# A change to a kernel

A Trainium2 kernel in raw Bass. Each change is traced through the code before it is run; then its result is given, and at the end why.

## The inputs

From the reference program:

~~~python
kernel_name = 'mk_prb_d1_jaxref_r8_3d9be5'
~~~

The reference program's inputs, by name, type and shape:

~~~text
L0_attn_x: float32 [16, 256, 128]
L0_attn_Wq: float32 [8, 8]
L0_attn_Wk: float32 [8, 8]
L0_attn_Wv: float32 [8, 8]
L0_ffn_gate_w: float32 [128, 16]
L0_ffn_gate_b: float32 [16]
L0_ffn_w1: float32 [16, 128, 176]
L0_ffn_b1: float32 [16, 176]
L0_ffn_w3: float32 [16, 128, 176]
L0_ffn_b3: float32 [16, 176]
L0_ffn_w2: float32 [16, 176, 128]
L0_ffn_b2: float32 [16, 128]
L0_ffn_sw1: float32 [128, 352]
L0_ffn_sb1: float32 [352]
L0_ffn_sw3: float32 [128, 352]
L0_ffn_sb3: float32 [352]
L0_ffn_sw2: float32 [352, 128]
L0_ffn_sb2: float32 [128]
~~~

## The kernel

This version passes the check below.

~~~python
import concourse.bass as bass
from concourse import mybir
from contextlib import ExitStack
ALU = mybir.AluOpType
ACT = mybir.ActivationFunctionType
AX = mybir.AxisListType
F32 = mybir.dt.float32
F32R = mybir.dt.float32r
BF16 = mybir.dt.bfloat16
I32 = mybir.dt.int32
U32 = mybir.dt.uint32
P = 128
C, T = 16, 256
N = C * T
NT = N // P
GT = 4
NG = NT // GT
GW = GT * P
NQ = NG // 2
QT = 2 * GT
NPOOL = 1
HT = NT // 2
H, D = 16, 8
NE, F = 16, 176
FH = F // 2
F2 = 2 * F
SF = 352
SCH = [(0, 128), (128, 128), (256, 96)]
NB = len(SCH)
CT = C // (NG // 2)
NS = (2 * N + NE * (P - 1)) // P
UN = 12
HELD = 4
ROW = P + 2
CL, NC = 2, NT // 2
YL = 8
EARLY = ((2, 3), (5, 6))
EG = 7
G_BANK = (4, 7)
EPS = 1e-5
BIG = 3.0e38
WQ = NE * F2 // NQ
NBIAS = NE * F2 + P
TQ = P // NE
K_ID, K_BLK, K_U, K_ONE = 0, 128, 256, 384
K_REV = 512
K_TILE = K_REV + NE
K_TOK = K_TILE + NS
K_TOK2 = K_TOK + NT
K_PAD = K_TOK2 + NT
KW = K_PAD + NS
NY = 2 * N + NS * P
class Chain:
    def __init__(self, eng, sem):
        self.eng, self.sem, self.base, self.n = eng, sem, 0, 0
    def did(self, ins):
        ins.then_inc(self.sem, 1)
        self.n += 1
    def sync(self, ins=None):
        if ins is not None:
            self.did(ins)
        self.eng.wait_ge(self.sem, self.base + self.n)
    def turn(self, start, it, per):
        self.base, self.n = start + it * per, 0
    def after(self, total):
        self.base, self.n = 0, total
def build(nc, d):
    ctx = ExitStack()
    with ctx:
        def sb(name, shape, dt=F32):
            return ctx.enter_context(nc.sbuf_tensor(name, shape, dt))
        def sem(name):
            return ctx.enter_context(nc.semaphore(name))
        xslot = nc.dram_tensor("xslot", (NS * P, ROW), F32).ap()
        ydram = nc.dram_tensor("ydram", (NY, P), F32).ap()
        vdram = nc.dram_tensor("vdram", (1, C * P), F32).ap()
        bdram = nc.dram_tensor("bdram", (3, NBIAS), BF16).ap()
        kc = sb("kc", [P, KW])
        lbf = sb("lbf", [P, P], BF16)
        obf = sb("obf", [P, P], BF16)
        sel = sb("sel", [P, P], BF16)
        X = sb("X", [P, NT, P])
        XR = sb("XR", [P, NT, ROW])
        xnT = sb("xnT", [P, N])
        prod = sb("prod", [P, 2, GW])
        st = sb("st", [P, NT, 6])
        mv = sb("mv", [P, NT, 2])
        rstd = sb("rstd", [P, NT])
        eps = sb("eps", [P, 2])
        xsum = sb("xsum", [P, C])
        wbd = sb("wbd", [P, 3, P])
        cwc = wbd[:, 0, :]
        mbd = sb("mbd", [P, P])
        gw = sb("gw", [P, NE])
        gb = sb("gb", [P, NE])
        sw1 = sb("sw1", [P, SF])
        sw3 = sb("sw3", [P, SF])
        sw2 = sb("sw2", [P, NB, P])
        sbc = sb("sbc", [P, NB, 2])
        fw = sb("fw", [P, NS * ROW])
        fill = fw[:, :].rearrange("p (s r) -> p s r", r=ROW)
        w13 = fw[:, 0:NE * F2]
        w2 = fw[0:FH, NE * F2:NE * (F2 + 2 * P)]
        braw = sb("braw", [P, NBIAS // P])
        bres = sb("bres", [P, NBIAS // P])
        bprt = sb("bprt", [P, 3, NBIAS // P], BF16)
        w13h = sb("w13h", [P, NE * F2], F32R)
        w13l = sb("w13l", [P, NE * F2], F32R)
        rxh = sb("rxh", [P, 2, P], F32R)
        rxl = sb("rxl", [P, 2, P], F32R)
        bsh = sb("bsh", [P, P], BF16)
        bspw = XR[:].rearrange("p t r -> p (t r)")[:, 0:NE * F2 // 2]
        bsp = bspw.bitcast(BF16)
        b2m = sb("b2m", [P, TQ, P])
        cwT = sb("cwT", [P, NT // TQ, P])
        sc = sb("sc", [P, NT * H])
        sd = sb("sd", [P, C, 2 * H])
        pr = sb("pr", [P, C, 2 * H])
        alt = sb("alt", [P, NT, 2])
        mbf = sb("mbf", [P, NE, NT], BF16)
        cum = sb("cum", [P, NE, NT], BF16)
        gate = sb("gate", [P, 8, NT * NE])
        lg, ex, lg2, m1, m2, eq, slot = (gate[:, k].rearrange("p (t e) -> p t e", e=NE) for k in range(7))
        cwd = lg
        keep = gate[:, 7].rearrange("p (e t) -> p e t", t=NT)
        Vb = gate[:, 0:4].rearrange("p k w -> p (k w)").rearrange("p (c e) -> p c e", c=C)
        sm = sb("sm", [P, 8, NT])
        se = sb("se", [P, 8, NE])
        ntl = sb("ntl", [P, NE], I32)
        idx = sb("idx", [P, 2, NT], I32)
        emf = sb("emf", [1, NS])
        emi = sb("emi", [1, NS], I32)
        sS = sb("sS", [P, 2, NB, GW])
        sG = sb("sG", [P, 2, NB, GW])
        ecmp = prod[0:1].rearrange("p b w -> p (b w)").bitcast(BF16)[:, 0:NS * NE].rearrange("p (s e) -> p s e", e=NE)
        vS = sb("vS", [C, P])
        yl = XR[:].rearrange("p t r -> p (t r)")[:, 0:YL * 2 * CL * P].rearrange("p (b t k e) -> p b t k e", b=YL, k=2, e=P)
        ob = sS[:].rearrange("p b c w -> p (b c w)")[:, 0:YL * CL * P].rearrange("p (b w) -> p b w", b=YL)
        RX = fw[:, 0:UN * ROW].rearrange("p (u r) -> p u r", r=ROW)
        at = prod[:].rearrange("p b (k e) -> p (b k) e", e=P).rearrange("p (k b) e -> p k b e", b=2)
        prod_w = prod[:].rearrange("p b w -> p (b w)")
        sg = prod_w[:, 2 * P:2 * P + 2 * F].rearrange("p (b w) -> p b w", b=2)
        ra = prod_w[:, 2 * P + 2 * F:2 * P + 4 * F].rearrange("p (b w) -> p b w", b=2)
        Wk = fw[:, UN * ROW:UN * ROW + (UN + 4) * P]
        yb = Wk[:, 0:UN * P].rearrange("p (u e) -> p u e", e=P)
        raT = Wk[0:FH, UN * P:(UN + 4) * P].rearrange("p (b w) -> p b w", b=2)
        PS = ctx.enter_context(nc.psum_tensor("PS", [P, 8, 512], F32))
        MX, MX2, R1, R2, SUM, CW1, CW2 = range(7)
        NEX, TLF, PIN, BAS, OFF = range(5)
        ident = kc[:, K_ID:K_ID + P]
        rev_b = kc[:, K_REV:K_REV + NE].rearrange("p (a e) -> p a e", a=1).to_broadcast([P, HT, NE])
        def over_e(col):
            return col.rearrange("p (t a) -> p t a", a=1).to_broadcast([P, HT, NE])
        def norm_tiles(g, mine):
            cut = (g + 1) * GT - (NPOOL if g >= 2 else 0)
            return range(cut, (g + 1) * GT) if mine else range(g * GT, cut)
        l_x = [sem(f"l_x{g}") for g in range(NG // 2)]
        l_kc, l_gate, l_ws, l_sh, l_w13, l_w2, l_b = (sem(n) for n in ("l_kc", "l_gate", "l_ws", "l_sh", "l_w13", "l_w2", "l_b"))
        cd, ca, cp = sem("cd"), sem("ca"), sem("cp")
        k_bf, k_wbd, k_mbd, k_bprt, k_keep, k_eps = (sem(n) for n in ("k_bf", "k_wbd", "k_mbd", "k_bprt", "k_keep", "k_eps"))
        d_bst, d_bld, d_fill, d_vs, d_vb = (sem(n) for n in ("d_bst", "d_bld", "d_fill", "d_vs", "d_vb"))
        s_var, s_std, s_rs, s_xn, s_xp, s_tp, s_xt = (sem(n) for n in ("s_var", "s_std", "s_rs", "s_xn", "s_xp", "s_tp", "s_xt"))
        s_gl, s_y, s_pr = (sem(n) for n in ("s_gl", "s_y", "s_pr"))
        s_lg, s_dl, s_ds, s_exg, s_exa, s_v, s_vs = (sem(n) for n in ("s_lg", "s_dl", "s_ds", "s_exg", "s_exa", "s_v", "s_vs"))
        s_cum, s_tot, s_rk, s_em, s_idx, s_cw = (sem(n) for n in ("s_cum", "s_tot", "s_rk", "s_em", "s_idx", "s_cw"))
        s_up, s_sg, s_si, s_sm, s_z, s_za = (sem(n) for n in ("s_up", "s_sg", "s_si", "s_sm", "s_z", "s_za"))
        s_at, s_ax = sem("s_at"), sem("s_ax")
        l_b2, k_sel, k_xz, s_cwd, s_ct, s_cT, s_cc = (sem(n) for n in ("l_b2", "k_sel", "k_xz", "s_cwd", "s_ct", "s_cT", "s_cc"))
        d_sc = [[sem(f"d_sc{k}{h}") for h in range(2)] for k in range(2)]
        d_rx = [sem(f"d_rx{u}") for u in range(UN)]
        d_y = [sem(f"d_y{u}") for u in range(UN)]
        r_tp, r_xh, r_xl, r_up, r_sg, r_a, r_at, r_att, r_dn, r_y = (
            sem(n) for n in ("r_tp", "r_xh", "r_xl", "r_up", "r_sg", "r_a", "r_at", "r_att", "r_dn", "r_y"))
        d_yl = [sem(f"d_yl{b}") for b in range(YL)]
        d_o = [sem(f"d_o{b}") for b in range(YL)]
        p_gate = sem("p_gate")
        s_wh, s_wl = sem("s_wh"), sem("s_wl")
        s_f1, s_f2 = sem("s_f1"), sem("s_f2")
        x_v = d["x"].rearrange("(t p) e -> p t e", p=P)
        out_v = d["out"].rearrange("(t p) e -> p t e", p=P)
        y_v = ydram[0:2 * N, :].rearrange("(p t k) e -> p t k e", t=NT, k=2)
        xs_v = xslot.rearrange("(s p) r -> s p r", p=P)
        def j_turn(j, u, ahead):
            return loop_it[0] + (u + ahead) // UN
        loop_it = [None]
        def steps(eng, run, top=None):
            turns = (NS - 4) // UN
            for j in range(-1, 3 + UN):
                run(j, j, True)
            with eng.Fori(1, turns) as it:
                loop_it[0] = it
                if top:
                    top(it)
                for u in range(3, 3 + UN):
                    run(it * UN + u, u, False)
            for j in range(3 + turns * UN, NS + 4):
                run(j, j, True)
        def has(j, fixed):
            return not fixed or 0 <= j < NS
        block = ctx.enter_context(nc.Block())
        @block.sync
        def _(sp):
            def load_x(g):
                two = slice(g * QT, (g + 1) * QT)
                sp.dma_start(X[:, two, :], x_v[:, two, :]).then_inc(l_x[g], 16)
            load_x(0)
            sp.dma_start(kc[:], d["kc"]).then_inc(l_kc, 16)
            sp.dma_start(gw[:], d["gate_w"]).then_inc(l_gate, 16)
            sp.dma_start(gb[:], d["gate_b"].to_broadcast([P, NE])).then_inc(l_gate, 16)
            load_x(1)
            sp.dma_start(wbd[:].rearrange("p a b -> p (a b)"), d["wqk"]).then_inc(l_ws, 16)
            load_x(2)
            load_x(3)
            sp.dma_start(sw1[:], d["sw1"]).then_inc(l_sh, 16)
            sp.dma_start(sw3[:], d["sw3"]).then_inc(l_sh, 16)
            sp.dma_start(sw2[:, 0:2, :], d["sw2"][0:256, :].rearrange("(c p) n -> p c n", p=P)).then_inc(l_sh, 16)
            sp.dma_start(sw2[0:96, 2, :], d["sw2"][256:SF, :]).then_inc(l_sh, 16)
            sp.dma_start(sbc[:, 0:2, :], d["sb_a"]).then_inc(l_sh, 16)
            sp.dma_start(sbc[0:96, 2:3, :], d["sb_b"]).then_inc(l_sh, 16)
            sp.dma_start(braw[:], d["biases"]).then_inc(l_b, 16)
            sp.dma_start(b2m[:].rearrange("p t n -> p (t n)"), d["b2m"]).then_inc(l_b2, 16)
            sp.wait_ge(k_bprt, 1)
            for k in range(3):
                sp.dma_start(bdram[k].rearrange("(p w) -> p w", p=P), bprt[:, k, :]).then_inc(d_bst, 16)
            sp.wait_ge(d_bst, 48)
            sp.wait_ge(k_sel, 3)
            sp.dma_start(bsh[0:3, :], bdram[:, NBIAS - P:NBIAS]).then_inc(d_bld, 16)
            sp.wait_ge(d_fill, 16)
            sp.dma_start(w13, d["w13"]).then_inc(l_w13, 16)
            sp.dma_start(w2, d["w2"]).then_inc(l_w2, 16)
            sp.wait_ge(s_vs, 1)
            sp.dma_start(vdram.rearrange("a (c e) -> (a c) e", c=C), vS[:]).then_inc(d_vs, 16)
            sp.wait_ge(d_vs, 16)
            sp.wait_ge(s_idx, 4)
            sp.wait_ge(s_ct, 1)
            sp.dma_start(Vb.rearrange("p c e -> p (c e)"), vdram.to_broadcast([P, C * P])).then_inc(d_vb, 16)
            for k in range(2):
                for h in range(2):
                    sp.wait_ge(d_sc[k][h], 16 * (NT // 2))
            def load(j, u, used):
                if used is not None:
                    sp.wait_ge(d_y[u], 16 * used)
                sp.dma_start(RX[:, u, :], xs_v[j]).then_inc(d_rx[u], 16)
            sp.wait_ge(s_wl, NQ)
            for u in range(UN):
                load(u, u, None)
                if u == 0:
                    sp.wait_ge(k_xz, 1)
                    sp.dma_start(bsp[0:3, :], bdram[:, 0:NBIAS - P]).then_inc(d_bld, 16)
            with sp.Fori(1, NS // UN) as it:
                for u in range(UN):
                    load(it * UN + u, u, it)
            for j in range(NS - NS % UN, NS):
                load(j, j % UN, j // UN)
            for u in range(UN):
                sp.wait_ge(d_y[u], 16 * ((NS - u + UN - 1) // UN))
            def fetch(g, b):
                sp.dma_start(yl[:, b], y_v[:, bass.ds(g * CL, CL), :, :]).then_inc(d_yl[b], 16)
            for b in range(YL):
                fetch(b, b)
            with sp.Fori(0, NC // YL - 1) as it:
                for b in range(YL):
                    sp.wait_ge(s_f2, it * YL + b + 1)
                    fetch(it * YL + YL + b, b)
            for b in range(YL):
                sp.wait_ge(d_o[b], 16 * (NC // YL))
        @block.gpsimd
        def _(pool):
            ch = Chain(pool, cp)
            def gate():
                pool.sem_inc(p_gate, 1)
            pool.memset(keep, 1.0)
            pool.memset(bsh[:], 0.0).then_inc(k_sel, 1)
            pool.memset(sel[:], 0.0).then_inc(k_sel, 1)
            pool.wait_ge(k_sel, 2)
            pool.memset(sel[0:3, :], 1.0).then_inc(k_sel, 1)
            ch.did(pool.memset(fw[:, :], 0.0))
            pool.wait_ge(l_kc, 16)
            ch.sync()
            ch.did(pool.tensor_copy(fill[:, :, P:P + 1].bitcast(I32),
                                    kc[:, K_PAD:K_PAD + NS].bitcast(I32).rearrange("p (s a) -> p s a", a=1)))
            ch.did(pool.tensor_copy(XR[:, :, P:P + 1].bitcast(I32),
                                    kc[:, K_TOK:K_TOK + NT].bitcast(I32).rearrange("p (s a) -> p s a", a=1)))
            ch.sync()
            pool.dma_start(xslot.rearrange("(p s) r -> p (s r)", p=P),
                           fw[:, :]).then_inc(d_fill, 16)
            ch.did(pool.tensor_copy(alt[:, :, 0:1].bitcast(I32),
                                    kc[:, K_TOK2:K_TOK2 + NT].bitcast(I32).rearrange("p (s a) -> p s a", a=1)))
            def norm(g):
                if norm_tiles(g, 1):
                    pool.wait_ge(s_rs, g // 2 + 1)
                    for t in norm_tiles(g, 1):
                        ins = pool.tensor_scalar(XR[:, t, 0:P], X[:, t, :], mv[:, t, 0:1], rstd[:, t:t + 1],
                                                 ALU.subtract, ALU.mult)
                    ins.then_inc(s_xp, 1)
            for g in range(NG):
                norm(g)
            ch.sync(pool.memset(keep[:, :, 0:1], 0.0))
            pool.sem_inc(k_keep, 1)
            pool.wait_ge(l_b, 16)
            ch.sync(pool.tensor_copy(bprt[:, 0, :], braw[:]))
            ch.sync(pool.tensor_tensor(bres[:], braw[:], bprt[:, 0, :], ALU.subtract))
            ch.sync(pool.tensor_copy(bprt[:, 1, :], bres[:]))
            ch.sync(pool.tensor_tensor(bres[:], bres[:], bprt[:, 1, :], ALU.subtract))
            pool.tensor_copy(bprt[:, 2, :], bres[:]).then_inc(k_bprt, 1)
            pool.wait_ge(d_fill, 16)
            for k in range(2):
                for h in range(2):
                    half = slice(h * NT // 2, (h + 1) * NT // 2)
                    pool.wait_ge(s_idx, 2 * k + h + 1)
                    pool.wait_ge(s_cw, 2 * h + k + 1)
                    if k == 1:
                        pool.wait_ge(d_sc[0][h], 16 * (NT // 2))
                        ch.sync(pool.tensor_copy(XR[:, half, P:ROW], alt[:, half, :]))
                    for t in range(half.start, half.stop):
                        pool.indirect_dma_start(xslot, bass.IndirectOffsetOnAxis(ap=idx[:, k, t:t + 1], axis=0),
                                                XR[:, t, :], None).then_inc(d_sc[k][h], 16)
            for k in range(2):
                for h in range(2):
                    pool.wait_ge(d_sc[k][h], 16 * (NT // 2))
            pool.wait_ge(s_pr, NG)
            pool.memset(bspw, 0.0).then_inc(k_xz, 1)
            def run(j, u, fixed):
                if has(j - 3, fixed):
                    v = (u - 3) % UN
                    pool.wait_ge(r_y, j - 2)
                    gate()
                    pool.indirect_dma_start(ydram, bass.IndirectOffsetOnAxis(ap=RX[:, v, P:P + 1].bitcast(I32), axis=0),
                                            yb[:, v, :], None).then_inc(d_y[v], 16)
            steps(pool, run)
        @block.vector
        def _(dve):
            ch = Chain(dve, cd)
            def stats(q):
                dve.wait_ge(l_x[q], 16)
                for t in range(q * QT, (q + 1) * QT):
                    ins = dve.bn_stats(st[:, t, :], X[:, t, :])
                ch.sync(ins)
                for t in range(q * QT, (q + 1) * QT):
                    ins = dve.bn_aggr(mv[:, t, :], st[:, t, :])
                ins.then_inc(s_var, 1)
            def invert(q):
                dve.wait_ge(s_std, q + 1)
                v = rstd[:, q * QT:(q + 1) * QT]
                dve.reciprocal(v, v).then_inc(s_rs, 1)
            def norm(g):
                dve.wait_ge(s_rs, g // 2 + 1)
                for t in norm_tiles(g, 0):
                    ins = dve.tensor_scalar(XR[:, t, 0:P], X[:, t, :], mv[:, t, 0:1], rstd[:, t:t + 1],
                                            ALU.subtract, ALU.mult)
                ins.then_inc(s_xn, 1)
            def pick(half, logits, mx, r, m):
                ch.sync(dve.tensor_reduce(sm[:, mx, half], logits[:, half], AX.X, ALU.max))
                ch.sync(dve.tensor_tensor(eq[:, half], logits[:, half], over_e(sm[:, mx, half]), ALU.is_equal))
                ch.sync(dve.tensor_tensor(eq[:, half], eq[:, half], rev_b, ALU.mult))
                ch.sync(dve.tensor_reduce(sm[:, r, half], eq[:, half], AX.X, ALU.max))
                ch.sync(dve.tensor_tensor(m[:, half], over_e(sm[:, r, half]), rev_b, ALU.is_equal))
            def choose(h):
                half = slice(h * HT, (h + 1) * HT)
                dve.wait_ge(l_gate, 32)
                dve.wait_ge(s_gl, (h + 1) * NG // 2)
                ch.sync(dve.tensor_tensor(lg[:, half], PS[:, G_BANK[h], 0:HT * NE].rearrange("p (t e) -> p t e", e=NE),
                                          gb[:].rearrange("p (a e) -> p a e", a=1).to_broadcast([P, HT, NE]), ALU.add))
                pick(half, lg, MX, R1, m1)
                dve.tensor_tensor(ex[:, half], lg[:, half], over_e(sm[:, MX, half]), ALU.subtract).then_inc(s_dl, 1)
                ch.sync(dve.scalar_tensor_tensor(out=lg2[:, half].rearrange("p t e -> p (t e)"),
                                                 in0=m1[:, half].rearrange("p t e -> p (t e)"), scalar=-BIG,
                                                 in1=lg[:, half].rearrange("p t e -> p (t e)"), op0=ALU.mult, op1=ALU.add))
                pick(half, lg2, MX2, R2, m2)
                ch.did(dve.tensor_tensor(mbf[:].rearrange("p e t -> p t e")[:, half], m1[:, half], m2[:, half], ALU.add))
            def weigh(h):
                half = slice(h * HT, (h + 1) * HT)
                dve.wait_ge(s_exg, h + 1)
                ch.did(dve.tensor_reduce(sm[:, SUM, half], ex[:, half], AX.X, ALU.add))
                ch.sync(dve.tensor_tensor(eq[:, half], ex[:, half], m2[:, half], ALU.mult))
                ch.did(dve.tensor_reduce(sm[:, CW2, half], eq[:, half], AX.X, ALU.add))
                ch.sync(dve.reciprocal(sm[:, CW1, half], sm[:, SUM, half]))
                dve.tensor_copy(XR[:, half, P + 1:P + 2], sm[:, CW1, half].rearrange("p (t a) -> p t a", a=1)).then_inc(s_cw, 1)
                dve.tensor_tensor(alt[:, half, 1:2], sm[:, CW2, half].rearrange("p (t a) -> p t a", a=1),
                                  sm[:, CW1, half].rearrange("p (t a) -> p t a", a=1), ALU.mult).then_inc(s_cw, 1)
            def dense(h):
                half = slice(h * HT, (h + 1) * HT)
                ch.sync(dve.tensor_tensor(cwd[:, half], ex[:, half], m2[:, half], ALU.mult))
                ch.sync(dve.tensor_tensor(cwd[:, half], cwd[:, half], m1[:, half], ALU.add))
                dve.tensor_tensor(cwd[:, half], cwd[:, half], over_e(sm[:, CW1, half]), ALU.mult).then_inc(s_cwd, 1)
            dve.memset(eps[:], EPS).then_inc(k_eps, 1)
            stats(0)
            invert(0)
            norm(0)
            norm(1)
            stats(1)
            invert(1)
            norm(2)
            stats(2)
            norm(3)
            invert(2)
            dve.wait_ge(l_ws, 16)
            dve.wait_ge(l_kc, 16)
            stats(3)
            dve.tensor_tensor(wbd[:], wbd[:], kc[:, K_BLK:K_BLK + P].rearrange("p (a b) -> p a b", a=1)
                              .to_broadcast([P, 3, P]), ALU.mult).then_inc(k_wbd, 1)
            dve.tensor_copy(lbf[:], kc[:, K_U:K_U + P])
            dve.tensor_copy(obf[:], kc[:, K_ONE:K_ONE + P]).then_inc(k_bf, 1)
            norm(4)
            norm(5)
            invert(3)
            norm(6)
            norm(7)
            choose(0)
            weigh(0)
            choose(1)
            ch.sync()
            dve.wait_ge(k_keep, 1)
            dve.tensor_tensor_scan(cum[:].rearrange("p e t -> p (e t)"), keep.rearrange("p e t -> p (e t)"),
                                   mbf[:].rearrange("p e t -> p (e t)"), 0.0, ALU.mult, ALU.add).then_inc(s_cum, 1)
            dve.wait_ge(s_tot, 1)
            ch.sync(dve.tensor_scalar(ntl[:], PS[:, 7, 0:NE], 127.0, None, ALU.add))
            ch.sync(dve.tensor_scalar(ntl[:], ntl[:], 7, None, ALU.arith_shift_right))
            ch.sync(dve.tensor_copy(se[:, TLF, :], ntl[:]))
            ch.sync(dve.tensor_tensor_scan(se[:, PIN, :], kc[:, K_ONE:K_ONE + NE], se[:, TLF, :], 0.0, ALU.mult, ALU.add))
            ch.sync(dve.tensor_tensor(se[:, BAS, :], se[:, PIN, :], se[:, TLF, :], ALU.subtract))
            ch.sync(dve.tensor_scalar(se[:, OFF, :], se[:, BAS, :], float(P), None, ALU.mult))
            dve.wait_ge(s_rk, 1)
            def place(h):
                half = slice(h * HT, (h + 1) * HT)
                ch.sync(dve.tensor_tensor(slot[:, half], PS[:, 4, :].rearrange("p (e t) -> p t e", e=NE)[:, half],
                                          se[:, OFF:OFF + 1, :].to_broadcast([P, HT, NE]), ALU.add))
            def index(k, h):
                half = slice(h * HT, (h + 1) * HT)
                m, r = ((m1, R1), (m2, R2))[k]
                ch.sync(dve.tensor_tensor(eq[:, half], slot[:, half], m[:, half], ALU.mult))
                ch.sync(dve.tensor_reduce(sm[:, r, half], eq[:, half], AX.X, ALU.add))
                dve.tensor_copy(idx[:, k, half], sm[:, r, half]).then_inc(s_idx, 1)
            for h in range(2):
                place(h)
                index(0, h)
            weigh(1)
            for h in range(2):
                dense(h)
            def gated(g, b):
                for c, (_, m) in enumerate(SCH):
                    if isinstance(g, int) and g < 2:
                        dve.wait_ge(s_si, g * NB + c + 1)
                    else:
                        dve.wait_ge(s_sg, 2 * (g * NB + c) + 2)
                    dve.tensor_tensor(sS[0:m, b, c, :], sS[0:m, b, c, :], sG[0:m, b, c, :], ALU.mult).then_inc(s_sm, 1)
            def add_z(g, b):
                dve.wait_ge(s_z, g + 1)
                v = X[:, bass.ds(g * GT, GT), :].rearrange("p t e -> p (t e)")
                dve.tensor_tensor(v, PS[:, 4 + b, :], v, ALU.add).then_inc(s_za, 1)
            def attend(part):
                for k in range(CT):
                    c = part * CT + k
                    prv = pr[:, bass.ds(c, 1), :].rearrange("p a (b h) -> p (a b) h", b=2).rearrange(
                        "p b (h a) -> p b h a", a=1).to_broadcast([P, 2, H, D])
                    vbv = Vb[:, bass.ds(c, 1), :].rearrange("p a (h e) -> p a h e", h=H).to_broadcast([P, 2, H, D])
                    ins = dve.tensor_tensor(at[:, k].rearrange("p b (h e) -> p b h e", h=H), prv, vbv, ALU.mult)
                ins.then_inc(s_at, 1)
                dve.wait_ge(s_at, part + 1)
                xv = X[:, bass.ds(part * CT * 2, CT * 2), :].rearrange("p t e -> p (t e)")
                dve.tensor_tensor(xv, xv, at[:].rearrange("p k b e -> p (k b e)"), ALU.add).then_inc(s_ax, 1)
            def score(g):
                dve.wait_ge(s_y, g + 1)
                dve.tensor_tensor(prod[:, g % 2, :].rearrange("p (t e) -> p t e", t=GT),
                                  PS[:, 6 + g % 2, :].rearrange("p (t e) -> p t e", t=GT),
                                  XR[:, g * GT:(g + 1) * GT, 0:P], ALU.mult).then_inc(s_pr, 1)
                dve.wait_ge(s_pr, g + 1)
                ch.did(dve.tensor_reduce(sc[:, g * GT * H:(g + 1) * GT * H],
                                         prod[:, g % 2, :].rearrange("p (r d) -> p r d", d=D), AX.X, ALU.add))
            gated(0, 0)
            score(0)
            score(1)
            gated(1, 1)
            for h in range(2):
                index(1, h)
            for g in range(2, NG):
                score(g)
            ch.sync()
            ch.sync(dve.tensor_tensor(
                ecmp, kc[0:1, K_TILE:K_TILE + NS].rearrange("p (s a) -> p s a", a=1).to_broadcast([1, NS, NE]),
                se[0:1, PIN:PIN + 1, :].to_broadcast([1, NS, NE]), ALU.is_ge))
            ch.sync(dve.tensor_reduce(emf[:], ecmp, AX.X, ALU.add))
            dve.tensor_scalar(emi[:], emf[:], float(NE - 1), None, ALU.min).then_inc(s_em, 1)
            for g in (0, 1):
                add_z(g, g)
            for g in (2, 3):
                gated(g, g % 2)
                for q in (2 * g - 4, 2 * g - 3):
                    dve.wait_ge(s_wh, q + 1)
                    cols = slice(q * WQ, (q + 1) * WQ)
                    dve.tensor_tensor(w13l[:, cols], w13[:, cols], w13h[:, cols].bitcast(F32), ALU.subtract).then_inc(s_wl, 1)
            ch.sync()
            sc_v = sc[:].rearrange("p (c r) -> p c r", c=C)
            mxa = se[:, 6:8, :].rearrange("p a e -> p (a e)")
            ch.sync(dve.tensor_reduce(mxa, sc_v.rearrange("p c r -> p r c"), AX.X, ALU.max))
            dve.tensor_tensor(sd[:], sc_v, mxa.rearrange("p (a r) -> p a r", a=1).to_broadcast([P, C, 2 * H]),
                              ALU.subtract).then_inc(s_ds, 1)
            for g in (2, 3):
                add_z(g, g % 2)
            dve.wait_ge(s_exa, 1)
            asum = se[:, 6:8, :].rearrange("p a e -> p (a e)")
            ch.sync(dve.tensor_reduce(asum, pr[:].rearrange("p c r -> p r c"), AX.X, ALU.add))
            ch.sync(dve.reciprocal(asum, asum))
            ch.sync(dve.tensor_tensor(pr[:], pr[:], asum.rearrange("p (a r) -> p a r", a=1).to_broadcast([P, C, 2 * H]), ALU.mult))
            dve.wait_ge(d_vb, 16)
            dve.wait_ge(s_za, 4)
            attend(0)
            dve.wait_ge(s_ax, 1)
            attend(1)
            dve.wait_ge(s_ax, 2)
            with dve.Fori(2, NG // 2) as it:
                for b in range(2):
                    gated(it * 2 + b, b)
                attend(it)
                dve.wait_ge(s_ax, it + 1)
                for b in range(2):
                    add_z(it * 2 + b, b)
            def run(j, u, fixed):
                if has(j + 1, fixed):
                    b = (u + 1) % 2
                    dve.wait_ge(r_xh, j + 2)
                    dve.tensor_tensor(rxl[:, b, :], PS[:, b, 0:P], rxh[:, b, :].bitcast(F32), ALU.subtract).then_inc(r_xl, 1)
                if has(j, fixed):
                    b = u % 2
                    dve.wait_ge(r_sg, j + 1)
                    dve.wait_ge(r_at, max(j - 1, 0) if fixed else j - 1)
                    dve.tensor_tensor(ra[:, b, :], sg[:, b, :], PS[:, 2 + b, F:F2], ALU.mult).then_inc(r_a, 1)
                if has(j - 2, fixed):
                    b, v = u % 2, (u - 2) % UN
                    dve.wait_ge(r_dn, j - 1)
                    if not fixed:
                        dve.wait_ge(d_y[v], j_turn(j, u, -2) * 16)
                    elif j - 2 >= UN:
                        dve.wait_ge(d_y[v], 16 * ((j - 2) // UN))
                    dve.tensor_scalar(yb[:, v, :], PS[:, 6 + b, 0:P], RX[:, v, P + 1:P + 2], None, ALU.mult).then_inc(r_y, 1)
            steps(dve, run)
            def close(g, b, it, first):
                dve.wait_ge(d_yl[b], it * 16 + 16)
                if not first:
                    dve.wait_ge(d_o[b], it * 16)
                o = ob[:, b].rearrange("p (t e) -> p t e", t=CL)
                dve.tensor_tensor(o, yl[:, b, :, 0, :], X[:, bass.ds(g * CL, CL), :], ALU.add).then_inc(s_f1, 1)
                dve.wait_ge(s_f1, g + 1)
                dve.tensor_tensor(o, o, yl[:, b, :, 1, :], ALU.add).then_inc(s_f2, 1)
            for b in range(YL):
                close(b, b, 0, True)
            with dve.Fori(1, NC // YL) as it:
                for b in range(YL):
                    close(it * YL + b, b, it, False)
        @block.scalar
        def _(act):
            def deviation(q):
                act.wait_ge(s_var, q + 1)
                act.activation(rstd[:, q * QT:(q + 1) * QT], mv[:, q * QT:(q + 1) * QT, 1], ACT.Sqrt,
                               bias=eps[:, 0:1]).then_inc(s_std, 1)
            def early(n):
                g, c = n // NB, n % NB
                m = SCH[c][1]
                act.wait_ge(s_up, n + 1)
                act.activation(sS[0:m, g, c, :], PS[0:m, EARLY[n % 2][0], :], ACT.Identity, bias=sbc[0:m, c, 0:1]).then_inc(s_sg, 1)
                act.activation(sG[0:m, g, c, :], PS[0:m, EARLY[n % 2][1], :], ACT.Identity, bias=sbc[0:m, c, 1:2]).then_inc(s_sg, 1)
            def silus(g):
                for c, (_, m) in enumerate(SCH):
                    act.wait_ge(s_sg, 2 * (g * NB + c) + 2)
                    act.activation(sS[0:m, g, c, :], sS[0:m, g, c, :], ACT.Silu).then_inc(s_si, 1)
            def shifted_exp(h):
                act.wait_ge(s_dl, h + 1)
                v = ex[:, h * HT:(h + 1) * HT, :].rearrange("p t e -> p (t e)")
                act.activation(v, v, ACT.Exp).then_inc(s_exg, 1)
            act.wait_ge(k_eps, 1)
            act.activation(eps[:, 1:2], eps[:, 0:1], ACT.Sqrt)
            deviation(0)
            for g in range(NG):
                if g == 1:
                    deviation(1)
                    deviation(2)
                if g == 3:
                    deviation(3)
                act.wait_ge(s_tp, g + 1)
                for k in range(2):
                    act.activation(xnT[:, g * GW + k * T:g * GW + (k + 1) * T], PS[:, g % 2, k * T:(k + 1) * T],
                                   ACT.Copy, accum_out=xsum[:, 2 * g + k:2 * g + k + 1]).then_inc(s_xt, 1)
                if g == 2:
                    act.wait_ge(l_sh, 96)
                if g == 6:
                    shifted_exp(0)
                if g >= EG + 2:
                    early(g - EG - 2)
            def gates(g, b, c):
                m = SCH[c][1]
                k = (c + b) % 2
                act.wait_ge(s_up, g * NB + c + 1)
                act.activation(sS[0:m, b, c, :], PS[0:m, k, :], ACT.Silu, bias=sbc[0:m, c, 0:1]).then_inc(s_sg, 1)
                act.activation(sG[0:m, b, c, :], PS[0:m, 2 + k, :], ACT.Identity, bias=sbc[0:m, c, 1:2]).then_inc(s_sg, 1)
            for n in range(max(NG - 2 - EG, 0), 2):
                early(n)
            act.wait_ge(k_mbd, 1)
            act.activation(mbd[:], PS[:, 0, 0:P], ACT.Copy).then_inc(k_mbd, 1)
            act.wait_ge(s_v, 1)
            act.activation(vS[:], PS[0:C, 1, 0:P], ACT.Copy).then_inc(s_vs, 1)
            shifted_exp(1)
            for n in range(2, 2 * NB):
                early(n)
                if n == NB:
                    silus(0)
            silus(1)
            act.wait_ge(s_ct, 1)
            act.activation(cwT[:].rearrange("p q n -> p (q n)"), PS[:, 1, :], ACT.Copy).then_inc(s_cT, 1)
            act.wait_ge(l_w13, 16)
            for q in range(NQ):
                act.activation(w13h[:, q * WQ:(q + 1) * WQ], w13[:, q * WQ:(q + 1) * WQ], ACT.Copy).then_inc(s_wh, 1)
            for g in (2, 3):
                act.wait_ge(s_z, g - 1)
                for c in range(NB):
                    gates(g, g % 2, c)
            act.wait_ge(s_ds, 1)
            act.activation(pr[:].rearrange("p c r -> p (c r)"), sd[:].rearrange("p c r -> p (c r)"), ACT.Exp,
                           scale=float(P) ** -0.5).then_inc(s_exa, 1)
            with act.Fori(2, NG // 2) as it:
                for b in range(2):
                    act.wait_ge(s_z, it * 2 + b - 1)
                    for c in range(NB):
                        gates(it * 2 + b, b, c)
                act.wait_ge(s_z, it * 2)
                act.activation(cwc, cwT[:, bass.ds(it, 1), :].rearrange("p a n -> p (a n)"), ACT.Copy).then_inc(s_cc, 1)
            def run(j, u, fixed):
                if has(j + 1, fixed):
                    b = (u + 1) % 2
                    act.wait_ge(r_tp, j + 2)
                    act.wait_ge(r_up, max(j, 0) if fixed else j)
                    act.activation(rxh[:, b, :], PS[:, b, 0:P], ACT.Copy).then_inc(r_xh, 1)
                if has(j, fixed):
                    b = u % 2
                    act.wait_ge(r_up, j + 1)
                    act.wait_ge(r_a, max(j - 1, 0) if fixed else j - 1)
                    act.activation(sg[:, b, :], PS[:, 2 + b, 0:F], ACT.Silu).then_inc(r_sg, 1)
                if has(j - 1, fixed):
                    b = (u - 1) % 2
                    act.wait_ge(r_at, j)
                    act.wait_ge(r_dn, max(j - 2, 0) if fixed else j - 2)
                    act.activation(raT[:, b, :], PS[0:FH, 4 + b, 0:2 * P], ACT.Copy).then_inc(r_att, 1)
            steps(act, run)
            with act.Fori(0, NC // YL) as it:
                for b in range(YL):
                    g = it * YL + b
                    act.wait_ge(s_f2, g + 1)
                    act.dma_start(out_v[:, bass.ds(g * CL, CL), :], ob[:, b, :].rearrange("p (t e) -> p t e", t=CL)).then_inc(d_o[b], 16)
        @block.tensor
        def _(pe):
            pe.wait_ge(l_kc, 16)
            def turn(g):
                pe.wait_ge(s_xn, g + 1)
                if norm_tiles(g, 1):
                    pe.wait_ge(s_xp, g - 1)
                if g >= 2:
                    pe.wait_ge(s_xt, 2 * g - 2)
                for t in range(GT):
                    ins = pe.transpose(PS[:, g % 2, t * P:(t + 1) * P], XR[:, g * GT + t, 0:P], ident)
                ins.then_inc(s_tp, 1)
            def logits(g):
                pe.wait_ge(s_xt, 2 * g + 2)
                for t in range(g * GT, (g + 1) * GT):
                    k = t % HT
                    ins = pe.matmul(PS[:, G_BANK[t // HT], k * NE:(k + 1) * NE], xnT[:, t * P:(t + 1) * P], gw[:], start=True, stop=True)
                ins.then_inc(s_gl, 1)
            def project(g):
                if g >= 2:
                    pe.wait_ge(s_pr, g - 1)
                for t in range(GT):
                    tile = g * GT + t
                    ins = pe.matmul(PS[:, 6 + g % 2, t * P:(t + 1) * P], xnT[:, tile * P:(tile + 1) * P], mbd[:],
                                    start=True, stop=True)
                ins.then_inc(s_y, 1)
            def up(g, b, c, first):
                f, m = SCH[c]
                k = (c + b) % 2
                if not first:
                    pe.wait_ge(s_sg, 2 * (g * NB + c) - 2)
                xv = xnT[:, bass.ds(g * GW, GW)]
                pe.matmul(PS[0:m, k, :], sw1[:, f:f + m], xv, start=True, stop=True)
                pe.matmul(PS[0:m, 2 + k, :], sw3[:, f:f + m], xv, start=True, stop=True).then_inc(s_up, 1)
            def early(n):
                f, m = SCH[n % NB]
                if n >= 2:
                    pe.wait_ge(s_sg, 2 * n - 2)
                xv = xnT[:, (n // NB) * GW:(n // NB + 1) * GW]
                pe.matmul(PS[0:m, EARLY[n % 2][0], :], sw1[:, f:f + m], xv, start=True, stop=True)
                pe.matmul(PS[0:m, EARLY[n % 2][1], :], sw3[:, f:f + m], xv, start=True, stop=True).then_inc(s_up, 1)
            def down(g, b, first, gates_t):
                pe.wait_ge(s_sm, g * NB + NB)
                if not first:
                    pe.wait_ge(s_za, g - 1)
                for t in range(GT):
                    zt = PS[:, 4 + b, t * P:(t + 1) * P]
                    pe.matmul(zt, sel[:], bsh[:], start=True, stop=False)
                    pe.matmul(zt, gates_t, b2m[:, b * GT + t, :], start=False, stop=False)
                    for c, (_, m) in enumerate(SCH):
                        ins = pe.matmul(zt, sS[0:m, b, c, t * P:(t + 1) * P], sw2[0:m, c, :], start=False, stop=(c == NB - 1))
                ins.then_inc(s_z, 1)
            turn(0)
            turn(1)
            pe.wait_ge(l_gate, 32)
            for g in range(NG):
                logits(g)
                if g + 2 < NG:
                    turn(g + 2)
                if g == EG:
                    pe.wait_ge(l_sh, 96)
                if g >= EG:
                    early(g - EG)
            for n in range(NG - EG, 2):
                early(n)
            pe.wait_ge(k_wbd, 1)
            pe.wait_ge(s_xt, 2 * NG)
            pe.matmul(PS[:, 0, 0:P], wbd[:, 0, :], wbd[:, 1, :], start=True, stop=True).then_inc(k_mbd, 1)
            pe.matmul(PS[0:C, 1, 0:P], xsum[:], wbd[:, 2, :], start=True, stop=True).then_inc(s_v, 1)
            pe.wait_ge(k_bf, 1)
            pe.wait_ge(s_cum, 1)
            pe.matmul(PS[:, 7, 0:NE], obf[:], cum[:, :, NT - 1], start=True, stop=True).then_inc(s_tot, 1)
            pe.matmul(PS[:, 4, :], lbf[:], mbf[:].rearrange("p e t -> p (e t)"), start=True, stop=False)
            pe.matmul(PS[:, 4, :], obf[:], cum[:].rearrange("p e t -> p (e t)"), start=False, stop=True).then_inc(s_rk, 1)
            for n in range(2, 2 * NB):
                early(n)
            pe.wait_ge(s_vs, 1)
            pe.wait_ge(s_cwd, 2)
            for q in range(NT // TQ):
                ins = pe.transpose(PS[:, 1, q * P:(q + 1) * P], cwd[:, q * TQ:(q + 1) * TQ, :].rearrange("p t e -> p (t e)"), ident)
            ins.then_inc(s_ct, 1)
            pe.wait_ge(k_mbd, 2)
            pe.wait_ge(s_sg, 4 * NB)
            project(0)
            pe.wait_ge(s_idx, 1)
            project(1)
            pe.wait_ge(d_bld, 16)
            pe.wait_ge(l_b2, 16)
            pe.wait_ge(s_cT, 1)
            down(0, 0, True, cwT[:, 0, :])
            project(2)
            project(3)
            down(1, 1, True, cwT[:, 0, :])
            for g in range(4, NG):
                project(g)
            for g in (2, 3):
                for c in range(NB):
                    up(g, g % 2, c, False)
            down(2, 0, False, cwT[:, 1, :])
            down(3, 1, False, cwT[:, 1, :])
            with pe.Fori(2, NG // 2) as it:
                for b in range(2):
                    for c in range(NB):
                        up(it * 2 + b, b, c, False)
                pe.wait_ge(s_cc, it - 1)
                for b in range(2):
                    down(it * 2 + b, b, False, cwc)
            pe.wait_ge(s_wl, NQ)
            pe.wait_ge(l_w2, 16)
            pe.wait_ge(s_em, 1)
            pe.wait_ge(s_sg, 2 * NG * NB)
            held = [pe.alloc_register(f"expert{v}") for v in range(HELD)]
            def read_expert(j, u):
                at = slice(j, j + 1) if isinstance(j, int) else bass.ds(j, 1)
                pe.reg_load(held[u % HELD], emi[0:1, at])
            def expert(u):
                return pe.snap(held[u % HELD], min_val=0, max_val=NE - 1)
            def run(j, u, fixed):
                if has(j + 1, fixed):
                    b, v = (u + 1) % 2, (u + 1) % UN
                    pe.wait_ge(d_rx[v], 16 * ((j + 1) // UN + 1) if fixed else j_turn(j, u, 1) * 16 + 16)
                    pe.transpose(PS[:, b, 0:P], RX[:, v, 0:P], ident).then_inc(r_tp, 1)
                if has(j, fixed):
                    b = u % 2
                    e = expert(u)
                    pe.matmul(PS[:, 2 + b, 0:F2], sel[:], bsp[:, bass.ds(e * F2, F2)], start=True, stop=False)
                    pe.wait_ge(r_xl, j + 1)
                    for k, (x, w) in enumerate(((rxh, w13h), (rxl, w13h), (rxh, w13l))):
                        ins = pe.matmul(PS[:, 2 + b, 0:F2], x[:, b, :], w[:, bass.ds(e * F2, F2)], start=False, stop=(k == 2))
                    ins.then_inc(r_up, 1)
                    if has(j + 1, fixed):
                        read_expert(j + 1, u + 1)
                if has(j - 1, fixed):
                    b = (u - 1) % 2
                    pe.wait_ge(r_a, j)
                    if fixed and j == 1:
                        pe.wait_ge(s_za, NG)
                    pe.transpose(PS[0:FH, 4 + b, 0:P], ra[:, b, 0:FH], ident)
                    pe.transpose(PS[0:FH, 4 + b, P:2 * P], ra[:, b, FH:F], ident).then_inc(r_at, 1)
                if has(j - 2, fixed):
                    b = u % 2
                    e = expert(u - 2)
                    pe.wait_ge(r_att, j - 1)
                    if not has(j - 1, fixed):
                        pe.wait_ge(r_y, j - 3)
                    for k in range(2):
                        ins = pe.matmul(PS[:, 6 + b, 0:P], raT[:, b, k * P:(k + 1) * P],
                                        w2[:, bass.ds(e * 2 * P + k * P, P)], start=(k == 0), stop=(k == 1))
                    ins.then_inc(r_dn, 1)
            pe.wait_ge(d_bld, 32)
            read_expert(0, 0)
            steps(pe, run)
def constants():
    import numpy as np
    k = np.zeros((P, KW), np.float32)
    i, j = np.arange(P)[:, None], np.arange(P)[None, :]
    k[:, K_ID:K_ID + P] = i == j
    k[:, K_BLK:K_BLK + P] = i // D == j // D
    k[:, K_U:K_U + P] = -1.0 * (i >= j)
    k[:, K_ONE:K_ONE + P] = 1
    k[:, K_REV:K_REV + NE] = NE - np.arange(NE)
    k[:, K_TILE:K_TILE + NS] = np.arange(NS)
    kb = k.view(np.int32)
    kb[:, K_TOK:K_TOK + NT] = (i * NT + np.arange(NT)[None, :]) * 2
    kb[:, K_TOK2:K_TOK2 + NT] = kb[:, K_TOK:K_TOK + NT] + 1
    kb[:, K_PAD:K_PAD + NS] = 2 * N + i * NS + np.arange(NS)[None, :]
    return k
def arrays_of(inp):
    import numpy as np
    a = {n: np.asarray(v) for n, v in inp.items()}
    f = "L0_ffn_"
    w13 = np.concatenate([a[f + "w1"], a[f + "w3"]], axis=2)
    b13 = np.concatenate([a[f + "b1"], a[f + "b3"]], axis=1)
    b2m = np.zeros((P, TQ * P), np.float32)
    for t in range(TQ):
        b2m[t * NE:(t + 1) * NE, t * P:(t + 1) * P] = a[f + "b2"]
    r = {
        "x": a["L0_attn_x"].reshape(N, P),
        "kc": constants(),
        "wqk": np.concatenate([np.tile(a["L0_attn_Wq"], (H, H)), np.tile(a["L0_attn_Wk"], (H, H)),
                               np.tile(a["L0_attn_Wv"].T, (H, H))], axis=1),
        "gate_w": a[f + "gate_w"], "gate_b": a[f + "gate_b"].reshape(1, NE),
        "biases": np.concatenate([b13.reshape(-1), a[f + "sb2"]]).reshape(P, NBIAS // P),
        "b2m": b2m,
        "sw1": a[f + "sw1"], "sw3": a[f + "sw3"], "sw2": a[f + "sw2"],
        "sb_a": np.stack([a[f + "sb1"][:256].reshape(2, P).T, a[f + "sb3"][:256].reshape(2, P).T], axis=2),
        "sb_b": np.stack([a[f + "sb1"][256:], a[f + "sb3"][256:]], axis=1)[:, None, :],
        "w13": w13.transpose(1, 0, 2).reshape(P, NE * F2),
        "w2": a[f + "w2"].reshape(NE, 2, FH, P).transpose(2, 0, 1, 3).reshape(FH, NE * 2 * P),
    }
    return {n: np.ascontiguousarray(v) for n, v in r.items()}
def program(nc, arrays):
    d = {n: nc.dram_tensor(f"in_{n}", v.shape, mybir.dt.from_np(v.dtype), kind="ExternalInput").ap()
         for n, v in arrays.items()}
    d["out"] = nc.dram_tensor("out_0", (N, P), F32, kind="ExternalOutput").ap()
    build(nc, d)
def kernel(**inputs):
    import concourse.bacc as bacc
    from concourse.bass_utils import run_bass_kernel_spmd
    arrays = arrays_of(inputs)
    nc = bacc.Bacc("TRN2", target_bir_lowering=False, num_devices=1)
    program(nc, arrays)
    r = run_bass_kernel_spmd(nc, [{f"in_{n}": v for n, v in arrays.items()}], core_ids=[0])
    return r.results[0]["out_0"].reshape(C, T, P)
~~~

## The check

Each version is built for the chip and then run in the instruction-level simulator with its race detector on. The run must end, and the outputs must be finite and agree with the reference within bounds. A version can fail by a data race, a semaphore race, a deadlock, NaN or inf, wrong values, a read of memory that it has not written, or a refusal by the build. The simulator fills memory that was never written with NaN and refuses most reads of bytes that still belong to an earlier tile. The race detector takes semaphore waits and drains, with what follows from them, as order. Queue order serves between TensorE's matmuls and transposes, except in the row-tile case below; on another engine it does not order a compute instruction's write after an earlier compute instruction's read, whatever the distance. It also counts as data races, when nothing orders them, two engines on one PSUM bank and 32-partition quadrant, reads included; two matmuls from different row tiles of one tiling mode into one bank and quadrant; and two Pool instructions in which different Q7 cores both read or both write the same 16 partitions, the cores being counted from each operand's start partition. A wait on an engine's compute instruction covers its earlier compute instructions. Most reads of SBUF or PSUM bytes last written under another tensor's name are refused, padding included.

## Change 1, to the kernel above

~~~diff
--- before.py
+++ after.py
@@ -31,7 +31,9 @@
 NS = (2 * N + NE * (P - 1)) // P
 UN = 12
 HELD = 4
-ROW = P + 2
+ROW = P + 16
+FZ = 10
+FA = NS // FZ
 CL, NC = 2, NT // 2
 YL = 8
 EARLY = ((2, 3), (5, 6))
@@ -48,8 +50,8 @@
 K_TOK = K_TILE + NS
 K_TOK2 = K_TOK + NT
 K_PAD = K_TOK2 + NT
-KW = K_PAD + NS
-NY = 2 * N + NS * P
+KW = K_PAD + 1
+NY = 2 * N + P
 class Chain:
     def __init__(self, eng, sem):
         self.eng, self.sem, self.base, self.n = eng, sem, 0, 0
@@ -97,8 +99,8 @@
         sw3 = sb("sw3", [P, SF])
         sw2 = sb("sw2", [P, NB, P])
         sbc = sb("sbc", [P, NB, 2])
-        fw = sb("fw", [P, NS * ROW])
-        fill = fw[:, :].rearrange("p (s r) -> p s r", r=ROW)
+        fw = sb("fw", [P, NE * (F2 + 2 * P)])
+        fz = fw[:, 0:FZ * ROW]
         w13 = fw[:, 0:NE * F2]
         w2 = fw[0:FH, NE * F2:NE * (F2 + 2 * P)]
         braw = sb("braw", [P, NBIAS // P])
@@ -157,7 +159,7 @@
         l_x = [sem(f"l_x{g}") for g in range(NG // 2)]
         l_kc, l_gate, l_ws, l_sh, l_w13, l_w2, l_b = (sem(n) for n in ("l_kc", "l_gate", "l_ws", "l_sh", "l_w13", "l_w2", "l_b"))
         cd, ca, cp = sem("cd"), sem("ca"), sem("cp")
-        k_bf, k_wbd, k_mbd, k_bprt, k_keep, k_eps = (sem(n) for n in ("k_bf", "k_wbd", "k_mbd", "k_bprt", "k_keep", "k_eps"))
+        k_fz, k_bf, k_wbd, k_mbd, k_bprt, k_keep, k_eps = (sem(n) for n in ("k_fz", "k_bf", "k_wbd", "k_mbd", "k_bprt", "k_keep", "k_eps"))
         d_bst, d_bld, d_fill, d_vs, d_vb = (sem(n) for n in ("d_bst", "d_bld", "d_fill", "d_vs", "d_vb"))
         s_var, s_std, s_rs, s_xn, s_xp, s_tp, s_xt = (sem(n) for n in ("s_var", "s_std", "s_rs", "s_xn", "s_xp", "s_tp", "s_xt"))
         s_gl, s_y, s_pr = (sem(n) for n in ("s_gl", "s_y", "s_pr"))
@@ -218,6 +220,11 @@
             sp.dma_start(sbc[:, 0:2, :], d["sb_a"]).then_inc(l_sh, 16)
             sp.dma_start(sbc[0:96, 2:3, :], d["sb_b"]).then_inc(l_sh, 16)
             sp.dma_start(braw[:], d["biases"]).then_inc(l_b, 16)
+            xfill = xslot.rearrange("(p s) r -> p (s r)", p=P)
+            sp.wait_ge(k_fz, 2)
+            sp.dma_start(xfill[:, 0:FA * FZ * ROW].rearrange("p (a w) -> p a w", a=FA),
+                         fz.rearrange("p (a w) -> p a w", a=1).to_broadcast([P, FA, FZ * ROW])).then_inc(d_fill, 16)
+            sp.dma_start(xfill[:, FA * FZ * ROW:], fz[:, 0:(NS - FA * FZ) * ROW]).then_inc(d_fill, 16)
             sp.dma_start(b2m[:].rearrange("p t n -> p (t n)"), d["b2m"]).then_inc(l_b2, 16)
             sp.wait_ge(k_bprt, 1)
             for k in range(3):
@@ -225,7 +232,7 @@
             sp.wait_ge(d_bst, 48)
             sp.wait_ge(k_sel, 3)
             sp.dma_start(bsh[0:3, :], bdram[:, NBIAS - P:NBIAS]).then_inc(d_bld, 16)
-            sp.wait_ge(d_fill, 16)
+            sp.wait_ge(d_fill, 32)
             sp.dma_start(w13, d["w13"]).then_inc(l_w13, 16)
             sp.dma_start(w2, d["w2"]).then_inc(l_w2, 16)
             sp.wait_ge(s_vs, 1)
@@ -274,16 +281,15 @@
             pool.memset(sel[:], 0.0).then_inc(k_sel, 1)
             pool.wait_ge(k_sel, 2)
             pool.memset(sel[0:3, :], 1.0).then_inc(k_sel, 1)
-            ch.did(pool.memset(fw[:, :], 0.0))
+            pool.memset(fz, 0.0).then_inc(k_fz, 1)
+            pool.memset(XR[:, :, P + 2:ROW], 0.0)
             pool.wait_ge(l_kc, 16)
-            ch.sync()
-            ch.did(pool.tensor_copy(fill[:, :, P:P + 1].bitcast(I32),
-                                    kc[:, K_PAD:K_PAD + NS].bitcast(I32).rearrange("p (s a) -> p s a", a=1)))
+            pool.wait_ge(k_fz, 1)
+            pool.tensor_copy(fz.rearrange("p (s r) -> p s r", r=ROW)[:, :, P:P + 1].bitcast(I32),
+                             kc[:, K_PAD:K_PAD + 1].bitcast(I32).rearrange("p (s a) -> p s a", a=1)
+                             .to_broadcast([P, FZ, 1])).then_inc(k_fz, 1)
             ch.did(pool.tensor_copy(XR[:, :, P:P + 1].bitcast(I32),
                                     kc[:, K_TOK:K_TOK + NT].bitcast(I32).rearrange("p (s a) -> p s a", a=1)))
-            ch.sync()
-            pool.dma_start(xslot.rearrange("(p s) r -> p (s r)", p=P),
-                           fw[:, :]).then_inc(d_fill, 16)
             ch.did(pool.tensor_copy(alt[:, :, 0:1].bitcast(I32),
                                     kc[:, K_TOK2:K_TOK2 + NT].bitcast(I32).rearrange("p (s a) -> p s a", a=1)))
             def norm(g):
@@ -303,7 +309,7 @@
             ch.sync(pool.tensor_copy(bprt[:, 1, :], bres[:]))
             ch.sync(pool.tensor_tensor(bres[:], bres[:], bprt[:, 1, :], ALU.subtract))
             pool.tensor_copy(bprt[:, 2, :], bres[:]).then_inc(k_bprt, 1)
-            pool.wait_ge(d_fill, 16)
+            pool.wait_ge(d_fill, 32)
             for k in range(2):
                 for h in range(2):
                     half = slice(h * NT // 2, (h + 1) * NT // 2)
@@ -311,7 +317,7 @@
                     pool.wait_ge(s_cw, 2 * h + k + 1)
                     if k == 1:
                         pool.wait_ge(d_sc[0][h], 16 * (NT // 2))
-                        ch.sync(pool.tensor_copy(XR[:, half, P:ROW], alt[:, half, :]))
+                        ch.sync(pool.tensor_copy(XR[:, half, P:P + 2], alt[:, half, :]))
                     for t in range(half.start, half.stop):
                         pool.indirect_dma_start(xslot, bass.IndirectOffsetOnAxis(ap=idx[:, k, t:t + 1], axis=0),
                                                 XR[:, t, :], None).then_inc(d_sc[k][h], 16)
@@ -810,7 +816,7 @@
     kb = k.view(np.int32)
     kb[:, K_TOK:K_TOK + NT] = (i * NT + np.arange(NT)[None, :]) * 2
     kb[:, K_TOK2:K_TOK2 + NT] = kb[:, K_TOK:K_TOK + NT] + 1
-    kb[:, K_PAD:K_PAD + NS] = 2 * N + i * NS + np.arange(NS)[None, :]
+    kb[:, K_PAD:K_PAD + 1] = 2 * N + i
     return k
 def arrays_of(inp):
     import numpy as np
~~~

### Trace

1. The hunks in order.
- `ROW` goes from 130 to 144; `FZ = 10`; `FA = NS // FZ`. NS = (8192 + 2032) // 128 = 79, so FA = 7. Touches `XR`, `xslot`, `RX`, `Wk`.
- `KW = K_PAD + 1`, `NY = 2 * N + P` = 8320 rows of `ydram`.
- `fw` becomes `NE * (F2 + 2 * P)` = 9728 floats; `fz` is its first 1440; `fill` goes.
- New semaphore `k_fz`.
- SP waits `k_fz >= 2` and issues two fill DMAs from `fz` into `xslot`, both on `d_fill`.
- SP waits `d_fill >= 32` before the `w13` load.
- Pool: `memset(fz)`, a new `memset(XR[:, :, P + 2:ROW])`, a broadcast copy of the pad index into `fz`; the Pool fill DMA and two `ch.sync()` go.
- Pool waits `d_fill >= 32` before the scatters.
- The `alt` copy is narrowed to `P:P + 2`.
- The pad index becomes `2 * N + i`, one value per partition.

2. Space and views. `fw` falls from 79·130·4 = 41080 B to 38912 B; `XR` grows from 16640 B to 18432 B; `kc` loses 78·4 = 312 B. The net is 688 B less. `RX` takes 12·144 = 1728 floats and `Wk` ends at 1728 + 2048 = 3776. `w2` begins at 16·352 = 5632, so there is no overlap. `yl` needs 4096 and `bspw` 2816 floats of `XR`'s 4608. All fit.

3. Does the fill cover `xslot` once? Each partition row of `xfill` is 79·144 floats. The first DMA writes 7·1440 = 10080 from a broadcast source, the second writes (79 − 70)·144 = 1296 from `fz[:, 0:1296]`; the sum is 11376 = 79·144. The Trainium skill, "DMA: Bandwidth & Descriptors", allows a source to repeat. The partition dim leads, both sides are fp32, and SP may issue a plain copy.

4. `k_fz` and `d_fill`. `memset(fz)` gives 1; Pool waits 1 before the pad copy; the copy gives 2; SP waits 2. The second increment is issued only after the wait for 1, so each wait has one meaning. `d_fill` is waited only at 32, the full count of both DMAs. The `w13` load overwrites `fz` only after `sp.wait_ge(d_fill, 32)`. Can SP block? `k_fz` needs `l_kc`, which SP issued earlier. `k_bprt` needs `l_b`, issued before the new wait. No cycle forms.

5. The removed syncs. The first guarded the `fw` memset before the pad copy; `wait_ge(k_fz, 1)` takes its place. The second guarded the Pool fill DMA, which is gone. The copy into `XR[:, :, P:P + 1]` is counted by `ch.did` and covered by `ch.sync(pool.memset(keep[:, :, 0:1], 0.0))`, well before the scatters. The unsignalled `memset(XR[:, :, P + 2:ROW])` precedes it on Pool, and a wait on an engine's compute instruction covers its earlier compute instructions. Its columns 130..143 are disjoint from 0..127 (norm), 128 (token index) and 129 (`weigh`). Every byte the scatter reads in `XR[:, t, :]` has a writer under the name `XR`.

6. Pool neighbours. `memset(fz)`, `memset(XR...)` and the copies all start at partition 0 over 128 partitions, so each Q7 core keeps its own 16. The pad copy reads `kc` after `l_kc`. No cross-core pair appears.

7. Pad indices. Before, the row of `xslot` at r = p·79 + s carried `2N + p·79 + s` = 2N + r: each slot row had its own dump row in `ydram`. Now row r carries 2N + r // 79. The routed stage loads `xs_v[j]`, with `xs_v = xslot.rearrange("(s p) r -> s p r", p=P)`, which is rows j·128 .. j·128 + 127. Tile 0 has pads 2N + 0 (rows 0..78) and 2N + 1 (79..127). Tile 77 has rows 9856..9983, pads 2N + 124 (to 9874), 2N + 125 (9875..9953), 2N + 126 (9954..9983). Tile 78 has rows 9984..10111, pads 2N + 126 (to 10032) and 2N + 127. The largest index is 8319, inside NY = 8320.

8. Are there pad rows left at all? The 8192 routed rows fill at most 8192 of 79·128 = 10112 rows, so 1920 rows keep the pad index on every input. Each expert's last tile holds pads in its upper partitions, and tiles past the sum of `ntl` are all pad. That sum reaches 79 only if nearly every expert has a count of 1 mod 128; ordinarily several trailing tiles are wholly pad.

9. Within one scatter. The line is `pool.indirect_dma_start(ydram, bass.IndirectOffsetOnAxis(ap=RX[:, v, P:P + 1].bitcast(I32), axis=0), yb[:, v, :], None)`. A pad tile names at most three distinct destination rows for 128 partitions: tile 78 sends 49 partitions to row 8318 and 79 to row 8319. The same skill page states that scatter indices must be unique within one DMA, since each duplicate's write goes out on its own. These are writes to the same DRAM bytes that no semaphore can order. How the detector treats duplicates inside one DMA is not stated.

10. Between scatters. Tile 77 and tile 78 both write row 2N + 126 when those slots are pad. Tile 77 uses v = 5 and `d_y[5]`, tile 78 v = 6 and `d_y[6]`. Before the scatter of tile jj, Pool waits only `r_y >= jj + 1` (`pool.wait_ge(r_y, j - 2)` with j = jj + 3). What lies behind that increment? DVE waited `d_y[v]` at `16 * ((j - 2) // UN)`, which is the scatter of tile jj − 12 in the same slot. SP's `load` waits `d_y[u]` of the same slot too; the loads up to tile jj cover scatters up to jj − 12 only. Nothing makes tile 78's scatter wait for `d_y[5]` at its final count; that wait comes on SP after the loop. Both DMAs leave the same Pool queue, and the same skill page says this does not order their writes. Since no boundary row 128·j, j = 1 to 78, is a multiple of 79, every pair of neighbouring tiles shares a pad row at its boundary, so any two adjacent all-pad tiles give an unordered write after write on `ydram`.

11. Values. `y_v` reads `ydram[0:2 * N, :]` only, so the dump rows never reach the output. Pad rows have x = 0 and weight 0 from the memset, and the arithmetic on them stays finite as the biases are finite. The `alt` copy has matching shape [P, 16, 2]. `memset(bspw)` still follows the `d_sc` and `s_pr` waits. The result would be numerically right.

12. Weighing. The build should accept the change: space shrinks and the operands are legal. Semaphore counts close. The fault left is the shared dump rows: duplicates inside one scatter, certain on every input, and the same row written by neighbouring scatters with no wait between, near certain for the trailing pad tiles. The doubt is whether the detector follows indirect DMA destinations row by row. The forecast is a data race on `ydram` in the routed scatter stage.

Verdict before the run: it fails with a data race (chance of passing: 35 in 100).

### Result

The version failed with a data race.

~~~text
RaceCondition: Single-core race (core 0)
WRITE(ydram) without proper synchronization with prior op WRITE(ydram) that updates d_y11 to 96, but this WRITE only waited on d_y11 >= 80. Both are SDMA packets (numbered per (queue, engine) ring, over the whole run, in the order their producers registered them): prior is packets on SWDGE queue 0 (qPoolDynamic) engines 9,10,11,12,13,14,15 (#135 on engine 0); current is packets on SWDGE queue 0 (qPoolDynamic) engines 0,1,2,3,4,5,6 (#136 on engine 0): the two DMAs spray these bytes over their engines differently (or the simulator does not know which engine moves which byte of one of them, as fo [cut]
Prior Instruction I-678 :  PL DMACopy out=[dt.float32@ydram_set:[[128, 8320], [1, 128]]] in=[dt.float32@fw_set+3136:[[9728, 128], [1, 128]], dt.int32@fw_set+1712:[[9728, 128], [1, 1]], R[Pool_last_index_676]] queue=qPoolDynamic mode=Copy oob_is_err=True cce_op=AluOpType.bypass single_packet=False ant_dge_precooked=False  update:S[d_y11]+=16
Current Instruction I-685 :  PL DMACopy out=[dt.float32@ydram_set:[[128, 8320], [1, 128]]] in=[dt.float32@fw_set+1728:[[9728, 128], [1, 128]], dt.int32@fw_set+128:[[9728, 128], [1, 1]], R[Pool_last_index_683]] queue=qPoolDynamic mode=Copy oob_is_err=True cce_op=AluOpType.bypass single_packet=False ant_dge_precooked=False  update:S[d_y0]+=16
~~~

## Trying a fix

Step 10 found it: tile 71 (`d_y11` to 96) and tile 72 (`d_y0`) share pad row 2N + 116, xslot rows 9164..9242. A repair needs indices unique within each scatter, which also ends step 9's duplicates, and reused only after `UN` tiles, where `d_y` already orders them.

~~~diff
--- before.py
+++ after.py
@@ -33,6 +33,6 @@
 HELD = 4
 ROW = P + 16
-FZ = 10
-FA = NS // FZ
+FZ = UN
+FA = (NS + FZ - 1) // FZ
 CL, NC = 2, NT // 2
 YL = 8
@@ -51,6 +51,6 @@
 K_TOK2 = K_TOK + NT
 K_PAD = K_TOK2 + NT
-KW = K_PAD + 1
-NY = 2 * N + P
+KW = K_PAD + FZ
+NY = 2 * N + FZ * P
 class Chain:
     def __init__(self, eng, sem):
@@ -221,9 +221,10 @@
             sp.dma_start(sbc[0:96, 2:3, :], d["sb_b"]).then_inc(l_sh, 16)
             sp.dma_start(braw[:], d["biases"]).then_inc(l_b, 16)
-            xfill = xslot.rearrange("(p s) r -> p (s r)", p=P)
+            xfill = xslot.rearrange("(s p) r -> p s r", p=P)
             sp.wait_ge(k_fz, 2)
-            sp.dma_start(xfill[:, 0:FA * FZ * ROW].rearrange("p (a w) -> p a w", a=FA),
-                         fz.rearrange("p (a w) -> p a w", a=1).to_broadcast([P, FA, FZ * ROW])).then_inc(d_fill, 16)
-            sp.dma_start(xfill[:, FA * FZ * ROW:], fz[:, 0:(NS - FA * FZ) * ROW]).then_inc(d_fill, 16)
+            for s in range(0, NS, FZ):
+                w = min(FZ, NS - s)
+                sp.dma_start(xfill[:, s:s + w, :],
+                             fz[:, 0:w * ROW].rearrange("p (s r) -> p s r", r=ROW)).then_inc(d_fill, 16)
             sp.dma_start(b2m[:].rearrange("p t n -> p (t n)"), d["b2m"]).then_inc(l_b2, 16)
             sp.wait_ge(k_bprt, 1)
@@ -233,5 +234,5 @@
             sp.wait_ge(k_sel, 3)
             sp.dma_start(bsh[0:3, :], bdram[:, NBIAS - P:NBIAS]).then_inc(d_bld, 16)
-            sp.wait_ge(d_fill, 32)
+            sp.wait_ge(d_fill, 16 * FA)
             sp.dma_start(w13, d["w13"]).then_inc(l_w13, 16)
             sp.dma_start(w2, d["w2"]).then_inc(l_w2, 16)
@@ -287,6 +288,5 @@
             pool.wait_ge(k_fz, 1)
             pool.tensor_copy(fz.rearrange("p (s r) -> p s r", r=ROW)[:, :, P:P + 1].bitcast(I32),
-                             kc[:, K_PAD:K_PAD + 1].bitcast(I32).rearrange("p (s a) -> p s a", a=1)
-                             .to_broadcast([P, FZ, 1])).then_inc(k_fz, 1)
+                             kc[:, K_PAD:K_PAD + FZ].bitcast(I32).rearrange("p (s a) -> p s a", a=1)).then_inc(k_fz, 1)
             ch.did(pool.tensor_copy(XR[:, :, P:P + 1].bitcast(I32),
                                     kc[:, K_TOK:K_TOK + NT].bitcast(I32).rearrange("p (s a) -> p s a", a=1)))
@@ -310,5 +310,5 @@
             ch.sync(pool.tensor_tensor(bres[:], bres[:], bprt[:, 1, :], ALU.subtract))
             pool.tensor_copy(bprt[:, 2, :], bres[:]).then_inc(k_bprt, 1)
-            pool.wait_ge(d_fill, 32)
+            pool.wait_ge(d_fill, 16 * FA)
             for k in range(2):
                 for h in range(2):
@@ -817,5 +817,5 @@
     kb[:, K_TOK:K_TOK + NT] = (i * NT + np.arange(NT)[None, :]) * 2
     kb[:, K_TOK2:K_TOK2 + NT] = kb[:, K_TOK:K_TOK + NT] + 1
-    kb[:, K_PAD:K_PAD + 1] = 2 * N + i
+    kb[:, K_PAD:K_PAD + FZ] = 2 * N + np.arange(FZ)[None, :] * P + i
     return k
 def arrays_of(inp):
~~~

Tile j's pads now name 2N + (j % 12)·128 + p, so only tiles twelve apart share rows. DVE waits for the earlier scatter's `d_y` before raising `r_y`, which Pool awaits. Seven fills write 6·12 + 7 = 79 tiles and bring `d_fill` to 112, awaited in full. The largest index is 9727, below `NY` 9728; `kc` grows 44 B inside the space freed. The risk left is a later fault in the last tiles or the close. Chance of passing: 88 in 100.

The patched version passed the check.

The pass confirms the cause and that the whole patch closes the race; the patched version was not run on a chip, and no hunk was tested alone. It cures the fault without a new wait, giving up the broadcast fill (two DMAs become seven) and some of the saving in `NY` and `kc`. The forecast's "only tiles twelve apart share rows" should say a multiple of twelve. Its "A repair needs" is too strong for the reported race: making Pool wait for the neighbouring scatter's `d_y` count would order that pair as well.

## Why change 1 failed

The Trainium skill, "DMA: Bandwidth & Descriptors", gives the deciding rule: a shared queue does not order two DMAs' writes, whereas waiting for the first one's full completion count does. Before the change these same scatters were protected by one dump row per slot row, so no two wrote the same bytes.

By the code the unordered writes cannot change the output, as `y_v` reads just `ydram[0:2 * N, :]`; a chip was not run.

The trace in hindsight. Step 10 decided it. Its reach of jj − 12 is too short, though, wherever tile jj + 3 exists: PE transposes that tile before it signals `r_dn` for tile jj, and the load of tile jj + 3 waited for the scatter of tile jj − 9; the neighbours stay unordered all the same. The reported pair is 71 and 72, not its example 77 and 78.

Step 8 is false in "only if nearly every expert has a count of 1 mod 128": 79 tiles need 1920 pads inside the experts' tiles, which 16 counts of 8 mod 128 also give. Its "Each expert's last tile holds pads" fails for a count that is a multiple of 128.

The result shows that the detector does check indirect scatters against each other. The first fault of step 12, duplicates inside one scatter, is not what the message reports; the patched version has none, its indices being unique per tile. Step 11's right values were not reached by the failing run; the patched version's values passed.

To carry over. When dump rows for padding are shrunk or shared, list which indirect scatters can write the same destination row, and check that each such pair is ordered by the earlier DMA's completion semaphore. Check also that no single scatter names a row twice, since no wait can go between the writes of one DMA.
